# A change to a kernel

A Trainium2 kernel in raw Bass. Each change is traced through the code before it is run; then its result is given, and at the end why.

## The inputs

From the reference program:

~~~python
kernel_name = 'mk_seq_preln_d1_jaxref_r2_fae7c4'
~~~

The reference program's inputs, by name, type and shape:

~~~text
L0_attn_x: float32 [8, 2048, 512]
L0_attn_in_proj_w: float32 [512, 1536]
L0_attn_in_proj_b: float32 [1536]
L0_attn_short_w: float32 [512, 1, 3]
L0_attn_short_b: float32 [512]
L0_attn_fw1: float32 [1, 64]
L0_attn_fb1: float32 [64]
L0_attn_fw2: float32 [64, 128]
L0_attn_fb2: float32 [128]
L0_attn_fw3: float32 [128, 1024]
L0_attn_fb3: float32 [1024]
L0_attn_out_w: float32 [512, 512]
L0_attn_out_b: float32 [512]
L0_ffn_W: float32 [32, 512, 512]
L0_ffn_b: float32 [32, 512]
L0_ffn_ids: int32 [8]
L0_ffn_weights: float32 [8]
~~~

## The kernel

This version passes the check below. Parts that the changes do not touch are left out, as marked.

~~~python
from contextlib import ExitStack
import numpy as np
import concourse.bass as bass
from concourse import mybir
F32 = mybir.dt.float32
F32R = mybir.dt.float32r
I32 = mybir.dt.int32
ALU = mybir.AluOpType
ACT = mybir.ActivationFunctionType
P = 128
B = 8
L = 2048
C = 512
CT = C // P
N1H = P
N2 = L // N1H
N = 2 * L
SLOTS = P
ROWS = 2 * SLOTS
KG = 4
GROUPS = SLOTS // KG
GB = B + 1
NIDS = 8
NADAPT = 32
EPS = 1e-5
SUB = 4
def stage_matrices():
    n1 = np.arange(N1H)[:, None, None]
    n2 = np.arange(N2)[None, :, None]
# ... lines 30 to 33 left out
    s1 = np.zeros((N1H, N2, SLOTS, 2))
    s1[..., 0] = np.cos(ang)
    s1[..., 1] = -np.sin(ang)
    s1[:, :, 0, 0] = 1.0
    s1[:, :, 0, 1] = sign
    s1x = np.zeros((1, SLOTS, 2))
# ... lines 40 to 42 left out
    s1x[0, 0] = [1.0, -1.0]
# ... lines 44 to 92 left out
        "s1": in_groups(s1.reshape(N1H, N2, ROWS), 2).astype(np.float32),
        "s1x": in_groups(s1x.reshape(1, ROWS), 1).astype(np.float32),
# ... lines 95 to 102 left out
def pipelined(eng, outer, tiles, stages):
    fill = max(lag for _, lag in stages)
    def step(i, s, last):
        for stage, lag in stages:
            t = s - lag
            if t >= tiles and not last:
                stage(i + 1, t - tiles)
            elif 0 <= t < tiles:
                stage(i, t)
    for s in range(fill):
        step(0, s, False)
    def one_pass(i, last):
        for s in range(fill, tiles + fill):
            step(i, s, last)
    one_pass(0, False)
    with eng.Fori(1, outer - 1) as i:
        one_pass(i, False)
    one_pass(outer - 1, True)
def old(b, t, n):
    return not (isinstance(b, int) and b * N2 + t < n)
def hyena_adapter_kernel(nc, x, in_w, in_b, short_w, short_b, fw1, fb1, fw2, fb2, fw3, fb3,
                         out_w, out_b, w_ad, b_ad, ids, weights, consts, out):
    ctx = ExitStack()
    spec1 = nc.dram_tensor("spec1", [GB, ROWS * N2, C], F32, kind="Internal").ap()
    spec3 = nc.dram_tensor("spec3", [B, ROWS * N2, C], F32, kind="Internal").ap()
# ... lines 128 to 134 stand in the diff
    def mm3(pe, out_ps, w_hi, w_lo, d_hi, d_lo, first, last):
        pe.matmul(out_ps, w_hi, d_hi, start=first, stop=False)
        pe.matmul(out_ps, w_hi, d_lo, start=False, stop=False)
        return pe.matmul(out_ps, w_lo, d_hi, start=False, stop=last)
    def prep():
        with ExitStack() as st:
            def sb(name, shape, dt=F32):
                return st.enter_context(nc.sbuf_tensor(name, shape, dt))
# ... lines 143 to 148 stand in the diff
            w2s = sb("w2s", [64, P])
            b2c = sb("b2c", [P, 1])
            w3 = sb("w3", [P, 2 * C])
            w3s = sb("w3s", [P, C])
            b3r = sb("b3r", [1, 2 * C])
            b3s = sb("b3s", [1, C])
# ... lines 155 to 188 stand in the diff
            h2_done = sem("p_h2_done")
# ... lines 190 to 375 stand in the diff
                return st.enter_context(nc.sbuf_tensor(name, shape, dt))
            def ps(name):
                return st.enter_context(nc.psum_tensor(name, [P, C], F32))
            s1h = sb("s1h", [P, N2, ROWS], F32R)
            s1l = sb("s1l", [P, N2, ROWS], F32R)
# ... lines 381 to 400 left out
            vh = sb("vh", [P, 2, C], F32R)
# ... lines 402 to 413 stand in the diff
            passed_sp = sem("f_passed_sp")
            hi_split = sem("f_hi_split")
            small_in = sem("f_small_in")
            x_in = [sem(f"f_x_in{i}") for i in range(2)]
# ... lines 418 to 436 left out
            x2_out = sem("f_x2_out")
# ... lines 438 to 443 stand in the diff
                return b * Q + t // SUB
            @block.sync
            def _(sp):
                W3 = 3 * C
                for kt in range(CT):
                    sp.dma_start(raw[:, kt * W3:(kt + 1) * W3], in_w[kt * P:(kt + 1) * P, :]).then_inc(w_in, 16)
                sp.dma_start(bv3[:], in_b.rearrange("(a c) -> a c", a=1).partition_broadcast(P)).then_inc(small_in, 16)
# ... lines 451 to 458 stand in the diff
                    slot = (t // SUB) % 2
                    sp.wait_ge(x_free, group_no(b, t) + 1)
                    sp.dma_start(xg[:, slot], x[b].rearrange("(p n) c -> p n c", n=N2)[:, t:t + SUB, :]).then_inc(x_in[slot], 16)
                def store(b, t):
                    if t == 0:
                        sp.wait_ge(v_done, tile_no(b, 0) + 1)
                        sp.dma_start(first_v[b].rearrange("(a c) -> a c", a=1), v[0:1, 0, :]).then_inc(v0_out, 16)
                    if t % SUB != SUB - 1:
                        return
                    slot = (t // SUB) % 2
                    sp.wait_ge(s_out0, tile_no(b, t) + 1)
                    sp.wait_ge(s_out1, tile_no(b, t) + 1)
                    for j in range(2):
                        sp.dma_start(spec1[b].rearrange("(j p n) c -> j p n c", j=2, n=N2)[j, :, t - SUB + 1:t + 1, :],
                                     s1o[:, slot, j]).then_inc(s_stored[slot], 16)
                def store_x2(b, t):
# ... lines 475 to 477 left out
                    sp.wait_ge(x2_out, tile_no(b, t) + 1)
# ... lines 479 to 497 stand in the diff
                    act.wait_ge(norm_ready, group_no(b, t) + 1)
                    if old(b, t, 2):
                        act.wait_ge(t_ps, tile_no(b, t) - 1)
                    op = act.activation(xn[:, t % 2], xg[:, slot, t % SUB], ACT.Identity,
# ... lines 502 to 522 left out
                def x2_copy(b, t):
# ... lines 524 to 527 left out
                    act.activation(gto[:, slot, :, ct, :], psX[ct % 2][:].rearrange("p (n r) -> p n r", n=SUB),
                                   ACT.Identity, bias=bgc[:, ct:ct + 1]).then_inc(x2_out, 1)
                pipelined(act, B, N2, [(nt_high, 2), (v_high, 3), (norm, 1), (x2_copy, 6), (s_copy, 4)])
            @block.gpsimd
            def _(pool):
# ... lines 533 to 538 stand in the diff
                    if t % SUB:
# ... lines 540 to 556 left out
            def _(pe):
# ... lines 558 to 584 left out
                def stage1(b, t):
                    pe.wait_ge(v_lo, tile_no(b, t) + 1)
                    for j in range(2):
                        if old(b, t, 1):
                            pe.wait_ge((s_out0, s_out1)[j], tile_no(b, t))
                        mm = mm3(pe, psS[j][:], s1h[:, t, j * P:(j + 1) * P], s1l[:, t, j * P:(j + 1) * P],
                                 vh[:, t % 2], vl[:, t % 2], True, True)
                        mm.then_inc(s_ps, 1)
# ... lines 593 to 607 stand in the diff
                        return
                    slot = (t // SUB) % 2
                    n = group_no(b, t)
                    dve.wait_ge(x_in[slot], 16 * (b * (Q // 2) + t // (2 * SUB) + 1))
# ... lines 612 to 627 left out
                def v_bias(b, t):
                    dve.wait_ge(v_ps, tile_no(b, t) + 1)
                    if old(b, t, 2):
                        dve.wait_ge(v_lo, tile_no(b, t) - 1)
# ... lines 632 to 644 stand in the diff
                return st.enter_context(nc.sbuf_tensor(name, shape, dt))
            def ps(name):
                return st.enter_context(nc.psum_tensor(name, [P, C], F32))
# ... lines 648 to 672 left out
            def group(i, t):
                return i * 2 + t // GB
            def data_no(i, t):
                return group(i, t) * B + t % GB - 1
# ... lines 677 to 682 stand in the diff
            def _(sp):
                sp.dma_start(mats[:], consts["mid"]).then_inc(small_in, 16)
                def load(i, t):
                    if t % GB:
                        return
# ... lines 688 to 709 stand in the diff
                def stage2(i, t):
                    par = t // GB
                    if t % GB == 0:
# ... lines 713 to 734 left out
            def _(act):
# ... lines 736 to 754 left out
                def out_copy(i, t):
                    if t % GB == 0:
                        return
                    par, b = t // GB, t % GB - 1
                    act.wait_ge(w_ps, data_no(i, t) + 1)
# ... lines 760 to 766 stand in the diff
                    if t % GB == 0:
                        return
                    par, b = t // GB, t % GB - 1
# ... lines 770 to 801 left out
    def back():
        with ExitStack() as st:
            def sb(name, shape, dt=F32):
                return st.enter_context(nc.sbuf_tensor(name, shape, dt))
            def ps(name):
                return st.enter_context(nc.psum_tensor(name, [P, C], F32))
            s4 = sb("b_s4", [P, 2, N2, P])
            woh = sb("woh", [P, CT, C], F32R)
            wol = sb("wol", [P, CT, C], F32R)
            wfh = sb("wfh", [P, CT, C], F32R)
            wfl = sb("wfl", [P, CT, C], F32R)
            raw = sb("b_raw", [P, CT, C])
            edge = sb("b_edge", [P, 2, N2, C])
            v0 = sb("b_v0", [P, CT, B])
# ... lines 816 to 821 stand in the diff
            xin = sb("b_xin", [P, D, C])
# ... lines 823 to 832 left out
# ... lines 833 to 839 stand in the diff
            psC = [ps("b_psC0"), ps("b_psC1")]
# ... lines 841 to 851 stand in the diff
            g_in = [sem(f"b_g_in{i}") for i in range(2)]
            x_in = [sem(f"b_x_in{i}") for i in range(D)]
# ... lines 854 to 876 left out
            def no(b, t):
                return b * N2 + t
            @block.sync
            def _(sp):
# ... lines 881 to 883 left out
                with nc.allow_non_contiguous_dma(reason="4096 words, once"):
                    for ct in range(CT):
                        sp.dma_start(v0[:, ct], first_v.rearrange("b (c p) -> c p b", p=P)[ct]).then_inc(small_in, 16)
                sp.dma_start(bor[:], out_b.rearrange("(a c) -> a c", a=1).partition_broadcast(P)).then_inc(small_in, 16)
# ... lines 888 to 895 stand in the diff
                    sp.dma_start(fin[:, t % 2], spec3[b].rearrange("(j p n) c -> n p j c", j=2, n=N2)[t]).then_inc(f_in[t % 2], 16)
                def load_gate(b, t):
                    if old(b, t, 2):
# ... lines 899 to 906 left out
            def _(pool):
# ... lines 908 to 923 left out
                def correct(b, t):
# ... lines 925 to 928 left out
                    pool.tensor_tensor(corr[:, t % 2].rearrange("p (c r) -> p c r", c=CT),
                                       edge[:, 0, t].rearrange("p (c r) -> p c r", c=CT),
                                       v0b.to_broadcast([P, CT, P]), ALU.mult).then_inc(corr_step, 1)
                    pool.wait_ge(corr_step, no(b, t) + 1)
# ... lines 933 to 948 stand in the diff
                        act.wait_ge(o_ps, no(b, t) - 1)
                    act.activation(oh[:, t % 2], o[:], ACT.Copy).then_inc(o_hi, 1)
# ... lines 951 to 961 left out
                def store(b, t):
                    act.wait_ge(res_done, no(b, t) + 1)
                    act.dma_start(out[b].rearrange("(p n) c -> n p c", n=N2)[t], res[:, t % 2]).then_inc(out_stored[t % 2], 16)
                pipelined(act, B, N2, [(o_high, 1), (norm, 2), (z_high, 3), (store, 5)])
                for i in range(2):
                    act.wait_ge(out_stored[i], 16 * B * N2 // 2)
# ... lines 968 to 974 stand in the diff
                        pe.wait_ge(a_done, no(b, t) - 1)
                    for ct in range(CT):
                        for j in range(2):
                            mm = pe.matmul(psC[t % 2][:, ct * P:(ct + 1) * P], fin[:, t % 2, j, ct * P:(ct + 1) * P],
# ... lines 979 to 995 left out
                def adapt(b, t):
# ... lines 997 to 999 left out
                    for ct in range(CT):
                        mm = mm3(pe, psF[t % 2][:], zh[:, t % 2, ct * P:(ct + 1) * P], zl[:, t % 2, ct * P:(ct + 1) * P],
                                 wfh[:, ct], wfl[:, ct], ct == 0, ct == CT - 1)
                    mm.then_inc(ff_ps, 1)
# ... lines 1004 to 1012 stand in the diff
# ... lines 1013 to 1039 left out
                def z_low(b, t):
                    dve.wait_ge(z_hi, no(b, t) + 1)
                    dve.tensor_tensor(zl[:, t % 2], psT[t % 2][:], zh[:, t % 2].bitcast(F32), ALU.subtract).then_inc(z_lo, 1)
                def finish(b, t):
                    dve.wait_ge(ff_ps, no(b, t) + 1)
# ... lines 1045 to 1051 stand in the diff
    middle()
# ... lines 1053 to 1056 left out
def kernel(**inputs):
# ... lines 1058 to 1060 left out
    arrays, args, consts = {}, [], {}
    for name in _INS:
        a = np.ascontiguousarray(inputs[name])
        arrays[f"in_{name}_dram"] = a
        args.append(nc.dram_tensor(f"in_{name}_dram", a.shape, mybir.dt.from_np(a.dtype), kind="ExternalInput").ap())
# ... lines 1066 to 1068 left out
        consts[name] = nc.dram_tensor(f"const_{name}_dram", a.shape, mybir.dt.from_np(a.dtype), kind="ExternalInput").ap()
# ... lines 1070 to 1073 left out
~~~

## The check

Each version is built for the chip and then run in the instruction-level simulator with its race detector on. The run must end, and the outputs must be finite and agree with the reference within bounds. A version can fail by a data race, a semaphore race, a deadlock, NaN or inf, wrong values, a read of memory that it has not written, or a refusal by the build. The simulator fills memory that was never written with NaN and refuses most reads of bytes that still belong to an earlier tile. The race detector takes semaphore waits and drains, with what follows from them, as order. Queue order serves between TensorE's matmuls and transposes, except in the row-tile case below; on another engine it does not order a compute instruction's write after an earlier compute instruction's read, whatever the distance. It also counts as data races, when nothing orders them, two engines on one PSUM bank and 32-partition quadrant, reads included; two matmuls from different row tiles of one tiling mode into one bank and quadrant; and two Pool instructions in which different Q7 cores both read or both write the same 16 partitions, the cores being counted from each operand's start partition. A wait on an engine's compute instruction covers its earlier compute instructions. Most reads of SBUF or PSUM bytes last written under another tensor's name are refused, padding included.

## Change 1, to the kernel above

~~~diff
--- before.py
+++ after.py
@@ -128,7 +128,7 @@
     gate_t = nc.dram_tensor("gate_t", [B, N2, P, C], F32, kind="Internal").ap()
     first_v = nc.dram_tensor("first_v", [B, C], F32, kind="Internal").ap()
     edge_f = nc.dram_tensor("edge_f", [2, P, N2 * C], F32, kind="Internal").ap()
-    ad_wt = nc.dram_tensor("ad_wt", [P, CT * C], F32, kind="Internal").ap()
+    ad_mix = nc.dram_tensor("ad_mix", [P, CT, C], F32, kind="Internal").ap()
     ad_bias = nc.dram_tensor("ad_bias", [P, C], F32, kind="Internal").ap()
     def sem(name):
         return ctx.enter_context(nc.semaphore(name))
@@ -143,6 +143,7 @@
             def ps(name):
                 return st.enter_context(nc.psum_tensor(name, [P, C], F32))
             LP = L + 2
+            TQ = L // C
             pos = sb("pos", [64, L])
             w1c = sb("w1c", [64, 1])
             b1c = sb("b1c", [64, 1])
@@ -155,34 +156,31 @@
             b3c = sb("b3c", [P, CT])
             tapr = sb("tapr", [P, 3 * C])
             tapc = sb("tapc", [P, CT, 3])
+            minus_w2 = sb("minus_w2", [P, CT])
             sbc = sb("sbc", [P, CT])
             h1 = sb("h1", [64, L])
             h2 = sb("h2", [P, LP])
             inside = sb("inside", [1, LP])
             H = sb("H", [P, N2 + 2, C])
-            g = H
+            g = sb("g", [P, 2, C])
             gx = sb("gx", [P, 2, C])
+            gy = sb("gy", [P, 2, C])
             g_before = sb("g_before", [1, C])
             s1 = sb("ps1", [P, N2, ROWS])
             s1x = sb("ps1x", [1, ROWS])
-            s1o = sb("s1o", [P, 2, C])
+            s1o = sb("s1o", [P, 2, 2, C])
             ht = sb("ht", [P, L + 1])
             cum = sb("cum", [P, L])
             ones = sb("ones", [P, L])
             edge = sb("edge", [P, N2, P])
             edge2 = sb("edge2", [P, N2, P])
-            ident = sb("pident", [P, P])
-            wsum = sb("wsum", [P, CT, C])
-            wt = sb("wt", [P, CT, C])
-            wload = sb("wload", [P, CT, C])
-            bload = sb("bload", [P, C])
-            bsum = sb("bsum", [P, C])
-            wgt = sb("wgt", [P, NIDS])
-            idst = sb("idst", [1, NIDS], I32)
             pA = [ps("pA0"), ps("pA1")]
-            pB = [ps("pB0"), ps("pB1")]
-            loaded = sem("p_loaded")
-            ids_in = sem("p_ids_in")
+            pT = [ps("pT0"), ps("pT1")]
+            pB = [ps(f"pB{i}") for i in range(4)]
+            net_in = sem("p_net_in")
+            taps_in = sem("p_taps_in")
+            mats_in = sem("p_mats_in")
+            cols_in = sem("p_cols_in")
             zeroed = sem("p_zeroed")
             h1_done = sem("p_h1_done")
             h2_ps = sem("p_h2_ps")
@@ -190,186 +188,177 @@
             sliced = sem("p_sliced")
             H_ps = sem("p_H_ps")
             H_done = sem("p_H_done")
-            tap_step = sem("p_tap_step")
+            tap0 = sem("p_tap0")
+            tap1 = sem("p_tap1")
+            tap2 = sem("p_tap2")
+            tap01 = sem("p_tap01")
             g_done = sem("p_g_done")
+            before_done = sem("p_before_done")
             s1_ps = sem("p_s1_ps")
             s1_out = sem("p_s1_out")
-            s1_stored = sem("p_s1_stored")
+            s1_stored = [sem(f"p_s1_stored{i}") for i in range(2)]
             ht_ps = sem("p_ht_ps")
             ht_done = sem("p_ht_done")
+            neg_done = sem("p_neg_done")
             cum_done = sem("p_cum_done")
             edge_done = sem("p_edge_done")
             edge_stored = sem("p_edge_stored")
-            w_in = sem("p_w_in")
-            w_used = sem("p_w_used")
-            wt_ps = sem("p_wt_ps")
-            wt_done = sem("p_wt_done")
-            ad_stored = sem("p_ad_stored")
             block = st.enter_context(nc.Block())
-            LOADS = 15 * 16
             @block.sync
             def _(sp):
-                sp.dma_start(pos[:], consts["pos"].partition_broadcast(64)).then_inc(loaded, 16)
-                sp.dma_start(w1c[:], fw1.rearrange("a (p b) -> p (a b)", b=1)).then_inc(loaded, 16)
-                sp.dma_start(b1c[:], fb1.rearrange("(p b) -> p b", b=1)).then_inc(loaded, 16)
-                sp.dma_start(w2s[:], fw2).then_inc(loaded, 16)
-                sp.dma_start(b2c[:], fb2.rearrange("(p b) -> p b", b=1)).then_inc(loaded, 16)
-                sp.dma_start(w3[:], fw3).then_inc(loaded, 16)
-                sp.dma_start(b3r[:], fb3.rearrange("(a n) -> a n", a=1)).then_inc(loaded, 16)
-                with nc.allow_non_contiguous_dma(reason="512 words of bias, once"):
-                    sp.dma_start(b3c[:], fb3.rearrange("(c p two) -> p c two", p=P, two=2)[:, :, 1]).then_inc(loaded, 16)
-                    sp.dma_start(tapc[:], short_w.rearrange("(c p) a w -> p c (a w)", p=P)).then_inc(loaded, 16)
-                    sp.dma_start(sbc[:], short_b.rearrange("(c p) -> p c", p=P)).then_inc(loaded, 16)
-                sp.dma_start(tapr[:], short_w.rearrange("(o c) a w -> o (c a w)", o=1).partition_broadcast(P)).then_inc(loaded, 16)
-                sp.dma_start(wgt[:], weights.rearrange("(a n) -> a n", a=1).partition_broadcast(P)).then_inc(loaded, 16)
-                sp.dma_start(ident[:], consts["ident"]).then_inc(loaded, 16)
-                sp.dma_start(s1[:], consts["s1"]).then_inc(loaded, 16)
-                sp.dma_start(s1x[:], consts["s1x"]).then_inc(loaded, 16)
-                sp.dma_start(idst[:], ids.rearrange("(a n) -> a n", a=1)).then_inc(ids_in, 16)
-                sp.wait_ge(ids_in, 16)
-                for k in range(NIDS):
-                    which = sp.value_load(idst[0:1, k:k + 1], min_val=0, max_val=NADAPT - 1)
-                    if k >= 1:
-                        sp.wait_ge(w_used, 2 * k)
-                    sp.dma_start(wload[:], w_ad[bass.ds(which, 1)].rearrange("a (t p) d -> (a p) t d", p=P)).then_inc(w_in, 16)
-                    sp.dma_start(bload[:], b_ad[bass.ds(which, 1)].partition_broadcast(P)).then_inc(w_in, 16)
+                sp.dma_start(pos[:], consts["pos"].partition_broadcast(64)).then_inc(net_in, 16)
+                sp.dma_start(w1c[:], fw1.rearrange("a (p b) -> p (a b)", b=1)).then_inc(net_in, 16)
+                sp.dma_start(b1c[:], fb1.rearrange("(p b) -> p b", b=1)).then_inc(net_in, 16)
+                sp.dma_start(w2s[:], fw2).then_inc(net_in, 16)
+                sp.dma_start(b2c[:], fb2.rearrange("(p b) -> p b", b=1)).then_inc(net_in, 16)
+                sp.dma_start(w3[:], fw3).then_inc(net_in, 16)
+                sp.dma_start(b3r[:], fb3.rearrange("(a n) -> a n", a=1)).then_inc(net_in, 16)
+                sp.dma_start(tapr[:], short_w.rearrange("(o c) a w -> o (c a w)", o=1).partition_broadcast(P)).then_inc(taps_in, 16)
+                sp.dma_start(s1[:], consts["s1"]).then_inc(mats_in, 16)
+                sp.dma_start(s1x[:], consts["s1x"]).then_inc(mats_in, 16)
+                with nc.allow_non_contiguous_dma(reason="words of bias and taps by channel, once"):
+                    sp.dma_start(b3c[:], fb3.rearrange("(c p two) -> p c two", p=P, two=2)[:, :, 1]).then_inc(cols_in, 16)
+                    sp.dma_start(tapc[:], short_w.rearrange("(c p) a w -> p c (a w)", p=P)).then_inc(cols_in, 16)
+                    sp.dma_start(sbc[:], short_b.rearrange("(c p) -> p c", p=P)).then_inc(cols_in, 16)
                 for n2 in range(N2):
                     sp.wait_ge(s1_out, 2 * n2 + 2)
                     for j in range(2):
                         sp.dma_start(spec1[B].rearrange("(j p n) c -> n p j c", j=2, n=N2)[n2][:, j, :],
-                                     s1o[:, j, :]).then_inc(s1_stored, 16)
-                sp.wait_ge(s1_stored, 2 * 16 * N2)
-                sp.wait_ge(wt_done, CT)
-                sp.dma_start(ad_wt, wt[:].rearrange("p t c -> p (t c)")).then_inc(ad_stored, 16)
-                sp.wait_ge(w_used, 2 * NIDS)
-                sp.dma_start(ad_bias, bsum[:]).then_inc(ad_stored, 16)
-                sp.wait_ge(ad_stored, 32)
+                                     s1o[:, n2 % 2, j, :]).then_inc(s1_stored[n2 % 2], 16)
+                for i in range(2):
+                    sp.wait_ge(s1_stored[i], 16 * N2)
+                for ct in range(CT):
+                    sp.wait_ge(edge_done, 2 * ct + 2)
+                    for q, buf in ((0, edge), (1, edge2)):
+                        sp.dma_start(edge_f[q].rearrange("p (n c r) -> c p n r", n=N2, c=CT)[ct], buf[:]).then_inc(edge_stored, 16)
+                sp.wait_ge(edge_stored, 32 * CT)
             @block.gpsimd
             def _(pool):
-                pool.memset(ones[:], 1.0).then_inc(zeroed, 1)
                 pool.memset(inside[:], 1.0).then_inc(zeroed, 1)
-                pool.wait_ge(zeroed, 2)
-                pool.memset(inside[:, 0:1], 0.0).then_inc(zeroed, 1)
-                pool.memset(inside[:, LP - 1:LP], 0.0).then_inc(zeroed, 1)
                 pool.memset(h2[:, 0:1], 0.0).then_inc(zeroed, 1)
                 pool.memset(h2[:, LP - 1:LP], 0.0).then_inc(zeroed, 1)
                 pool.memset(ht[:, L:L + 1], 0.0).then_inc(zeroed, 1)
-                for ct in range(CT):
-                    pool.wait_ge(edge_done, 2 * ct + 2)
-                    for q, buf in ((0, edge), (1, edge2)):
-                        pool.dma_start(edge_f[q].rearrange("p (n c r) -> c p n r", n=N2, c=CT)[ct], buf[:]).then_inc(edge_stored, 16)
-                    pool.wait_ge(edge_stored, 32 * (ct + 1))
+                pool.memset(ones[:], 1.0).then_inc(zeroed, 1)
+                pool.wait_ge(zeroed, 5)
+                pool.memset(inside[:, 0:1], 0.0).then_inc(zeroed, 1)
+                pool.memset(inside[:, LP - 1:LP], 0.0).then_inc(zeroed, 1)
+                tap = tapr[:].rearrange("p (c w) -> p w c", w=3)
+                pool.wait_ge(taps_in, 16)
+                for n2 in range(N2):
+                    pool.wait_ge(H_done, n2 + 3)
+                    if n2 >= 2:
+                        pool.wait_ge(g_done, n2 - 1)
+                    pool.tensor_tensor(gy[:, n2 % 2], H[:, n2 + 2], tap[:, 2], ALU.mult).then_inc(tap2, 1)
             @block.scalar
             def _(act):
-                act.wait_ge(loaded, LOADS)
+                act.wait_ge(net_in, 16 * 7)
                 act.activation(h1[:], pos[:], ACT.Gelu, bias=b1c[:], scale=w1c[:]).then_inc(h1_done, 1)
-                for q in range(L // C):
+                for q in range(TQ):
                     act.wait_ge(h2_ps, q + 1)
                     act.activation(h2[:, 1 + q * C:1 + (q + 1) * C], pA[q % 2][:], ACT.Gelu, bias=b2c[:]).then_inc(h2_done, 1)
-                for e in range(N2 + 2):
-                    act.wait_ge(H_ps, e + 1)
-                    act.activation(H[:, e, :], pA[e % 2][:], ACT.Copy).then_inc(H_done, 1)
+                def s1_copy(n2):
+                    for j in range(2):
+                        act.wait_ge(s1_ps, 2 * n2 + j + 1)
+                        if n2 >= 2:
+                            act.wait_ge(s1_stored[n2 % 2], 32 * (n2 // 2))
+                        act.activation(s1o[:, n2 % 2, j, :], pB[2 * (n2 % 2) + j][:], ACT.Copy).then_inc(s1_out, 1)
+                for e in range(N2 + 4):
+                    if e < N2 + 2:
+                        act.wait_ge(H_ps, e + 1)
+                        act.activation(H[:, e, :], pA[e % 2][:], ACT.Copy).then_inc(H_done, 1)
+                    if e >= 4:
+                        s1_copy(e - 4)
+                act.wait_ge(cols_in, 48)
+                act.activation(minus_w2[:], tapc[:, :, 2], ACT.Copy, scale=-1.0).then_inc(neg_done, 1)
+                act.wait_ge(neg_done, 1)
                 for ct in range(CT):
                     if ct >= 1:
+                        act.wait_ge(cum_done, ct)
                         act.wait_ge(edge_done, 2 * ct)
-                    for q in range(L // C):
-                        act.wait_ge(ht_ps, ct * (L // C) + q + 1)
-                        act.activation(ht[:, q * C:(q + 1) * C], pA[q % 2][:], ACT.Identity,
+                    for q in range(TQ):
+                        act.wait_ge(ht_ps, ct * TQ + q + 1)
+                        act.activation(ht[:, q * C:(q + 1) * C], pT[q % 2][:], ACT.Identity,
                                        bias=b3c[:, ct:ct + 1]).then_inc(ht_done, 1)
-                for n2 in range(N2):
-                    for j in range(2):
-                        act.wait_ge(s1_ps, 2 * n2 + j + 1)
-                        if n2 >= 1:
-                            act.wait_ge(s1_stored, 32 * n2)
-                        act.activation(s1o[:, j, :], pB[j][:], ACT.Copy).then_inc(s1_out, 1)
+                    act.wait_ge(ht_done, (ct + 1) * TQ)
+                    act.wait_ge(zeroed, 7)
+                    if ct >= 1:
+                        act.wait_ge(edge_stored, 32 * ct)
+                    act.activation(edge[:], ht[:, 1:L + 1].rearrange("p (r n) -> p n r", n=N2), ACT.Copy,
+                                   scale=minus_w2[:, ct:ct + 1]).then_inc(edge_done, 1)
+                    act.wait_ge(cum_done, ct + 1)
+                    act.activation(edge2[:], cum[:].rearrange("p (r n) -> p n r", n=N2), ACT.Copy,
+                                   scale=sbc[:, ct:ct + 1]).then_inc(edge_done, 1)
             @block.tensor
             def _(pe):
-                pe.wait_ge(loaded, LOADS)
+                pe.wait_ge(net_in, 16 * 7)
                 pe.wait_ge(h1_done, 1)
-                for q in range(L // C):
+                for q in range(TQ):
                     if q >= 2:
                         pe.wait_ge(h2_done, q - 1)
                     pe.matmul(pA[q % 2][:], w2s[:], h1[:, q * C:(q + 1) * C], start=True, stop=True).then_inc(h2_ps, 1)
-                pe.wait_ge(h2_done, L // C)
+                pe.wait_ge(h2_done, TQ)
                 pe.wait_ge(sliced, 2)
                 pe.wait_ge(zeroed, 7)
-                for e in range(N2 + 2):
-                    if e >= 2:
-                        pe.wait_ge(H_done, e - 1)
-                    cols = slice(e, e + (N1H - 1) * N2 + 1, N2)
-                    pe.matmul(pA[e % 2][:], h2[:, cols], w3s[:], start=True, stop=False)
-                    pe.matmul(pA[e % 2][:], inside[:, cols], b3s[:], start=False, stop=True).then_inc(H_ps, 1)
-                pe.wait_ge(H_done, N2 + 2)
+                def stage1(n2):
+                    edge_row = n2 == N2 - 1
+                    pe.wait_ge(g_done, n2 + 1)
+                    for j in range(2):
+                        bank = pB[2 * (n2 % 2) + j]
+                        if n2 >= 2:
+                            pe.wait_ge(s1_out, 2 * (n2 - 1))
+                        mm = pe.matmul(bank[:], s1[:, n2, j * P:(j + 1) * P], g[:, n2 % 2, :], start=True, stop=not edge_row)
+                        if edge_row:
+                            pe.wait_ge(before_done, 1)
+                            mm = pe.matmul(bank[:], s1x[:, j * P:(j + 1) * P], g_before[:], start=False, stop=True)
+                        mm.then_inc(s1_ps, 1)
+                for e in range(N2 + 4):
+                    if e < N2 + 2:
+                        if e >= 2:
+                            pe.wait_ge(H_done, e - 1)
+                        cols = slice(e, e + (N1H - 1) * N2 + 1, N2)
+                        pe.matmul(pA[e % 2][:], h2[:, cols], w3s[:], start=True, stop=False)
+                        pe.matmul(pA[e % 2][:], inside[:, cols], b3s[:], start=False, stop=True).then_inc(H_ps, 1)
+                    if e == 4:
+                        pe.wait_ge(mats_in, 32)
+                    if e >= 4:
+                        stage1(e - 4)
                 for ct in range(CT):
-                    for q in range(L // C):
-                        n = ct * (L // C) + q
+                    for q in range(TQ):
+                        n = ct * TQ + q
                         if n >= 2:
                             pe.wait_ge(ht_done, n - 1)
-                        pe.matmul(pA[q % 2][:], w3s[:, ct * P:(ct + 1) * P], h2[:, 1 + q * C:1 + (q + 1) * C],
+                        pe.matmul(pT[q % 2][:], w3s[:, ct * P:(ct + 1) * P], h2[:, 1 + q * C:1 + (q + 1) * C],
                                   start=True, stop=True).then_inc(ht_ps, 1)
-                pe.wait_ge(g_done, 2)
-                for n2 in range(N2):
-                    edge_row = n2 == N2 - 1
-                    for j in range(2):
-                        if n2 >= 1:
-                            pe.wait_ge(s1_out, 2 * n2 + j - 1)
-                        mm = pe.matmul(pB[j][:], s1[:, n2, j * P:(j + 1) * P], g[:, n2, :], start=True, stop=not edge_row)
-                        if edge_row:
-                            mm = pe.matmul(pB[j][:], s1x[:, j * P:(j + 1) * P], g_before[:], start=False, stop=True)
-                        mm.then_inc(s1_ps, 1)
-                pe.wait_ge(w_used, 2 * NIDS)
-                pe.wait_ge(H_done, N2 + 2)
-                pe.wait_ge(ht_done, CT * L // C)
-                for d in range(CT):
-                    if d >= 2:
-                        pe.wait_ge(wt_done, d - 1)
-                    for o in range(CT):
-                        mm = pe.transpose(pA[d % 2][:, o * P:(o + 1) * P], wsum[:, o, d * P:(d + 1) * P], ident[:])
-                    mm.then_inc(wt_ps, 1)
             @block.vector
             def _(dve):
-                dve.wait_ge(loaded, LOADS)
+                dve.wait_ge(net_in, 16 * 7)
                 dve.tensor_copy(w3s[:], w3[:].rearrange("p (c two) -> p c two", two=2)[:, :, 1]).then_inc(sliced, 1)
                 dve.tensor_copy(b3s[:], b3r[:].rearrange("p (c two) -> p c two", two=2)[:, :, 1]).then_inc(sliced, 1)
-                dve.wait_ge(H_done, N2 + 2)
+                dve.wait_ge(taps_in, 16)
                 tap = tapr[:].rearrange("p (c w) -> p w c", w=3)
-                steps = 0
-                dve.tensor_tensor(g_before[:], H[0:1, 1, :], tap[0:1, 2, :], ALU.mult).then_inc(g_done, 1)
                 for n2 in range(N2):
-                    dve.tensor_tensor(g[:, n2, :], H[:, n2, :], tap[:, 0, :], ALU.mult).then_inc(tap_step, 1)
-                    for w in (1, 2):
-                        dve.tensor_tensor(gx[:, w - 1, :], H[:, n2 + w, :], tap[:, w, :], ALU.mult).then_inc(tap_step, 1)
-                    steps += 3
-                    for w in (1, 2):
-                        dve.wait_ge(tap_step, steps)
-                        last = dve.tensor_tensor(g[:, n2, :], g[:, n2, :], gx[:, w - 1, :], ALU.add)
-                        last.then_inc(tap_step, 1)
-                        steps += 1
-                    dve.wait_ge(tap_step, steps)
-                dve.sem_inc(g_done, 1)
+                    k = n2 % 2
+                    dve.wait_ge(H_done, n2 + 2)
+                    if n2 >= 2:
+                        dve.wait_ge(s1_ps, 2 * (n2 - 1))
+                    dve.tensor_tensor(g[:, k], H[:, n2], tap[:, 0], ALU.mult).then_inc(tap0, 1)
+                    if n2 >= 2:
+                        dve.wait_ge(tap01, n2 - 1)
+                    dve.tensor_tensor(gx[:, k], H[:, n2 + 1], tap[:, 1], ALU.mult).then_inc(tap1, 1)
+                    dve.wait_ge(tap0, n2 + 1)
+                    dve.wait_ge(tap1, n2 + 1)
+                    dve.tensor_tensor(gx[:, k], g[:, k], gx[:, k], ALU.add).then_inc(tap01, 1)
+                    dve.wait_ge(tap01, n2 + 1)
+                    dve.wait_ge(tap2, n2 + 1)
+                    dve.tensor_tensor(g[:, k], gx[:, k], gy[:, k], ALU.add).then_inc(g_done, 1)
+                    if n2 == 0:
+                        dve.tensor_tensor(g_before[:], H[0:1, 1, :], tap[0:1, 2, :], ALU.mult).then_inc(before_done, 1)
+                dve.wait_ge(zeroed, 7)
                 for ct in range(CT):
-                    dve.wait_ge(ht_done, (ct + 1) * (L // C))
-                    dve.wait_ge(zeroed, 7)
+                    dve.wait_ge(ht_done, (ct + 1) * TQ)
                     if ct >= 1:
-                        dve.wait_ge(edge_stored, 32 * ct)
+                        dve.wait_ge(edge_done, 2 * ct)
                     dve.tensor_tensor_scan(cum[:], ones[:], ht[:, 0:L], 0.0, ALU.mult, ALU.add).then_inc(cum_done, 1)
-                    dve.tensor_scalar(edge[:], ht[:, 1:L + 1].rearrange("p (r n) -> p n r", n=N2), tapc[:, ct, 2:3], -1.0,
-                                      ALU.mult, ALU.mult).then_inc(edge_done, 1)
-                    dve.wait_ge(cum_done, ct + 1)
-                    dve.tensor_scalar(edge2[:], cum[:].rearrange("p (r n) -> p n r", n=N2), sbc[:, ct:ct + 1], None,
-                                      ALU.mult).then_inc(edge_done, 1)
-                for k in range(NIDS):
-                    dve.wait_ge(w_in, 32 * (k + 1))
-                    if k == 0:
-                        dve.tensor_scalar(wsum[:], wload[:], wgt[:, 0:1], None, ALU.mult).then_inc(w_used, 1)
-                        dve.tensor_scalar(bsum[:], bload[:], wgt[:, 0:1], None, ALU.mult).then_inc(w_used, 1)
-                        continue
-                    dve.wait_ge(w_used, 2 * k)
-                    dve.scalar_tensor_tensor(wsum[:], wload[:], wgt[:, k:k + 1], wsum[:], ALU.mult, ALU.add).then_inc(w_used, 1)
-                    dve.scalar_tensor_tensor(bsum[:], bload[:], wgt[:, k:k + 1], bsum[:], ALU.mult, ALU.add).then_inc(w_used, 1)
-                for d in range(CT):
-                    dve.wait_ge(wt_ps, d + 1)
-                    dve.tensor_copy(wt[:, d, :], pA[d % 2][:]).then_inc(wt_done, 1)
     def front():
         with ExitStack() as st:
             def sb(name, shape, dt=F32):
@@ -402,12 +391,25 @@
             vl = sb("vl", [P, 2, C], F32R)
             s1o = sb("fs1o", [P, 2, 2, SUB, C])
             gto = sb("gto", [P, 2, SUB, CT, P])
-            raw = s1o[:].rearrange("p a b c d -> p (a b c d)")
+            raw = s1o[:].rearrange("p a b c d -> p (a b c d)")[:, 0:CT * 3 * C]
+            raw_s1 = gto[:].rearrange("p a n c r -> p (a n c r)")
+            ad_load = sb("ad_load", [P, CT, C])
+            ad_sum = sb("ad_sum", [P, CT, C])
+            adb_load = sb("adb_load", [P, C])
+            adb_sum = sb("adb_sum", [P, C])
+            wgt = sb("wgt", [P, NIDS])
+            idst = sb("idst", [1, NIDS], I32)
             psT = [ps("psT0"), ps("psT1")]
             psV = [ps("psV0"), ps("psV1")]
             psS = [ps("psS0"), ps("psS1")]
             psX = [ps("psX0"), ps("psX1")]
             w_in = sem("f_w_in")
+            s1_in = sem("f_s1_in")
+            ids_in = sem("f_ids_in")
+            ad_in = sem("f_ad_in")
+            ad_clear = sem("f_ad_clear")
+            ad_used = sem("f_ad_used")
+            ad_stored = sem("f_ad_stored")
             w_split = sem("f_w_split")
             power_set = sem("f_power_set")
             passed = sem("f_passed")
@@ -438,6 +440,7 @@
             x2_stored = [sem(f"f_x2_stored{i}") for i in range(2)]
             block = st.enter_context(nc.Block())
             Q = N2 // SUB
+            MIX = CT + 1
             def tile_no(b, t):
                 return b * N2 + t
             def group_no(b, t):
@@ -451,8 +454,19 @@
                 with nc.allow_non_contiguous_dma(reason="512 words of bias, once"):
                     sp.dma_start(bgc[:], in_b.rearrange("(c p w) -> p c w", p=P, w=3)[:, :, 2]).then_inc(small_in, 16)
                 sp.dma_start(ident[:], consts["ident"]).then_inc(small_in, 16)
-                sp.wait_ge(w_split, 2)
-                sp.dma_start(raw[:, 0:N2 * ROWS], consts["s1"].rearrange("p n r -> p (n r)")).then_inc(w_in, 16)
+                sp.dma_start(raw_s1, consts["s1"].rearrange("p n r -> p (n r)")).then_inc(s1_in, 16)
+                sp.dma_start(wgt[:], weights.rearrange("(a n) -> a n", a=1).partition_broadcast(P)).then_inc(ids_in, 16)
+                sp.dma_start(idst[:], ids.rearrange("(a n) -> a n", a=1)).then_inc(ids_in, 16)
+                sp.wait_ge(ids_in, 32)
+                def load_adapter(b, t):
+                    if t != 1:
+                        return
+                    which = sp.value_load(idst[0:1, b:b + 1] if isinstance(b, int) else idst[0:1, bass.ds(b, 1)],
+                                          min_val=0, max_val=NADAPT - 1)
+                    if old(b, t, N2):
+                        sp.wait_ge(ad_used, MIX * b)
+                    sp.dma_start(ad_load[:], w_ad[bass.ds(which, 1)].rearrange("a (t p) d -> (a p) t d", p=P)).then_inc(ad_in, 16)
+                    sp.dma_start(adb_load[:], b_ad[bass.ds(which, 1)].partition_broadcast(P)).then_inc(ad_in, 16)
                 def load_x(b, t):
                     if t % SUB:
                         return
@@ -479,19 +493,23 @@
                     sp.sem_inc(passed_sp, 1)
                     sp.dma_start(gate_t[b].rearrange("n p c -> p n c")[:, t - SUB + 1:t + 1, :],
                                  gto[:, slot].rearrange("p n c r -> p n (c r)")).then_inc(x2_stored[slot], 16)
-                pipelined(sp, B, N2, [(load_x, 0), (store, 8), (store_x2, 10)])
+                pipelined(sp, B, N2, [(load_x, 0), (load_adapter, 4), (store, 8), (store_x2, 10)])
+                sp.wait_ge(ad_used, MIX * B)
+                sp.dma_start(ad_mix, ad_sum[:]).then_inc(ad_stored, 16)
+                sp.dma_start(ad_bias, adb_sum[:]).then_inc(ad_stored, 16)
+                sp.wait_ge(ad_stored, 32)
                 for slot in range(2):
                     sp.wait_ge(s_stored[slot], 16 * 2 * B * Q // 2)
                     sp.wait_ge(x2_stored[slot], 16 * B * Q // 2)
                 sp.wait_ge(v0_out, 16 * B)
             @block.scalar
             def _(act):
-                wraw = raw[:, 0:CT * 3 * C].rearrange("p (k c w) -> p k c w", k=CT, w=3)
+                wraw = raw.rearrange("p (k c w) -> p k c w", k=CT, w=3)
                 act.wait_ge(w_in, 16 * CT)
                 act.activation(wvh[:], wraw[:, :, :, 0], ACT.Copy).then_inc(hi_split, 1)
                 act.activation(wgh[:], wraw[:, :, :, 2], ACT.Copy).then_inc(hi_split, 1)
-                act.wait_ge(w_in, 16 * (CT + 1))
-                act.activation(s1h[:].rearrange("p n r -> p (n r)"), raw[:, 0:N2 * ROWS], ACT.Copy).then_inc(hi_split, 1)
+                act.wait_ge(s1_in, 16)
+                act.activation(s1h[:].rearrange("p n r -> p (n r)"), raw_s1, ACT.Copy).then_inc(hi_split, 1)
                 act.wait_ge(small_in, 48)
                 def norm(b, t):
                     slot = (t // SUB) % 2
@@ -533,6 +551,8 @@
                 pool.memset(power[:], -0.5).then_inc(power_set, 1)
                 pool.memset(eps[:], EPS).then_inc(power_set, 1)
                 pool.memset(minus[:], -1.0).then_inc(power_set, 1)
+                pool.memset(ad_sum[:], 0.0).then_inc(ad_clear, 1)
+                pool.memset(adb_sum[:], 0.0).then_inc(ad_clear, 1)
                 pool.wait_ge(w_split, 3)
                 pool.wait_ge(power_set, 3)
                 def scalars(b, t):
@@ -593,15 +613,16 @@
                 pipelined(pe, B, N2, [(turn, 2), (project_v, 3), (project_x2, 6), (stage1, 4)])
             @block.vector
             def _(dve):
-                wraw = raw[:, 0:CT * 3 * C].rearrange("p (k c w) -> p k c w", k=CT, w=3)
+                wraw = raw.rearrange("p (k c w) -> p k c w", k=CT, w=3)
                 dve.wait_ge(hi_split, 2)
                 dve.tensor_tensor(wvl[:], wraw[:, :, :, 0], wvh[:].bitcast(F32), ALU.subtract).then_inc(w_split, 1)
                 dve.tensor_tensor(wgl[:], wraw[:, :, :, 2], wgh[:].bitcast(F32), ALU.subtract).then_inc(w_split, 1)
                 dve.wait_ge(hi_split, 3)
-                dve.tensor_tensor(s1l[:].rearrange("p n r -> p (n r)"), raw[:, 0:N2 * ROWS],
+                dve.tensor_tensor(s1l[:].rearrange("p n r -> p (n r)"), raw_s1,
                                   s1h[:].rearrange("p n r -> p (n r)").bitcast(F32), ALU.subtract).then_inc(w_split, 1)
                 dve.wait_ge(w_split, 3)
                 dve.wait_ge(small_in, 48)
+                dve.wait_ge(ids_in, 32)
                 dve.sem_inc(x_free, 2)
                 def moments(b, t):
                     if t % SUB:
@@ -632,13 +653,24 @@
                     if t == 2:
                         dve.wait_ge(v0_out, 16 * (b + 1))
                     dve.tensor_tensor(v[:, t % 2], psV[t % 2][:], bvr, ALU.add).then_inc(v_done, 1)
+                def mix(b, t):
+                    if t % SUB and t != 2:
+                        return
+                    k = 1 if t == 2 else t // SUB + (t > 2)
+                    dve.wait_ge(ad_in, 32 * (b + 1))
+                    dve.wait_ge(ad_clear, 2)
+                    if old(b, t, 1):
+                        dve.wait_ge(ad_used, MIX * b + k)
+                    w = wgt[:, b:b + 1] if isinstance(b, int) else wgt[:, bass.ds(b, 1)]
+                    src, dst = (adb_load[:], adb_sum[:]) if t == 2 else (ad_load[:, t // SUB], ad_sum[:, t // SUB])
+                    dve.scalar_tensor_tensor(dst, src, w, dst, ALU.mult, ALU.add).then_inc(ad_used, 1)
                 def s_copy(b, t):
                     slot = (t // SUB) % 2
                     dve.wait_ge(s_ps, 2 * tile_no(b, t) + 2)
                     if t % SUB == 0 and old(b, t, 2 * SUB):
                         dve.wait_ge(s_stored[slot], 32 * (b * (Q // 2) + t // (2 * SUB)))
                     dve.tensor_copy(s1o[:, slot, 1, t % SUB], psS[1][:]).then_inc(s_out1, 1)
-                pipelined(dve, B, N2, [(nt_low, 2), (v_bias, 3), (moments, 0), (s_copy, 4)])
+                pipelined(dve, B, N2, [(nt_low, 2), (v_bias, 3), (moments, 0), (s_copy, 4), (mix, 8)])
     def middle():
         with ExitStack() as st:
             def sb(name, shape, dt=F32):
@@ -677,6 +709,11 @@
             def kind(m, i, t):
                 first = isinstance(i, int) and i == 0 and t < GB
                 return mats[:, m if first else m + 4, :]
+            def rows_of(spec_dram, g):
+                by_group = spec_dram.rearrange("b (g p) c -> g p b c", p=P)
+                if isinstance(g, int):
+                    return by_group[g]
+                return by_group[bass.ds(g, 1)].rearrange("g p b c -> (g p) b c")
             def early(i, t, first_groups=2):
                 return isinstance(i, int) and i == 0 and t // GB < first_groups
             @block.sync
@@ -688,22 +725,8 @@
                     par = t // GB
                     if not early(i, t):
                         sp.wait_ge(z_ps, (group(i, t) - 1) * B)
-                    sp.dma_start(xin[:, par], spec1.rearrange("b (g p) c -> g p b c", p=P)[group(i, t)]
-                                 if isinstance(i, int) else
-                                 spec1.rearrange("b (g p) c -> g p b c", p=P)[bass.ds(group(i, t), 1)].rearrange(
-                                     "g p b c -> (g p) b c")).then_inc(x_in[par], 16)
-                def store(i, t):
-                    if t % GB != GB - 1:
-                        return
-                    par = t // GB
-                    sp.wait_ge(w_out, data_no(i, t) + 1)
-                    sp.dma_start(spec3.rearrange("b (g p) c -> g p b c", p=P)[group(i, t)]
-                                 if isinstance(i, int) else
-                                 spec3.rearrange("b (g p) c -> g p b c", p=P)[bass.ds(group(i, t), 1)].rearrange(
-                                     "g p b c -> (g p) b c"), wo[:, par]).then_inc(stored[par], 16)
-                pipelined(sp, GROUPS // 2, T, [(load, 0), (store, 2)])
-                for par in range(2):
-                    sp.wait_ge(stored[par], 16 * GROUPS // 2)
+                    sp.dma_start(xin[:, par], rows_of(spec1, group(i, t))).then_inc(x_in[par], 16)
+                pipelined(sp, GROUPS // 2, T, [(load, 0)])
             @block.tensor
             def _(pe):
                 pe.wait_ge(small_in, 16)
@@ -760,7 +783,15 @@
                     if b == 0 and not early(i, t):
                         act.wait_ge(stored[par], 16 * i)
                     act.activation(wo[:, par, b, :], psW[b % 2][:], ACT.Copy).then_inc(w_out, 1)
-                pipelined(act, GROUPS // 2, T, [(spectrum, 0), (swap, 0), (out_copy, 3)])
+                def store(i, t):
+                    if t % GB != GB - 1:
+                        return
+                    par = t // GB
+                    act.wait_ge(w_out, data_no(i, t) + 1)
+                    act.dma_start(rows_of(spec3, group(i, t)), wo[:, par]).then_inc(stored[par], 16)
+                pipelined(act, GROUPS // 2, T, [(spectrum, 0), (swap, 0), (out_copy, 3), (store, 4)])
+                for par in range(2):
+                    act.wait_ge(stored[par], 16 * GROUPS // 2)
             @block.gpsimd
             def _(pool):
                 def cross_part(i, t):
@@ -816,6 +847,7 @@
             bor = sb("bor", [P, C])
             bfr = sb("bfr", [P, C])
             ident = sb("b_ident", [P, P])
+            ad_raw = sb("b_ad_raw", [P, CT, C])
             D = 4
             fin = sb("b_fin", [P, 2, 2, C])
             gin = sb("b_gin", [P, 2, CT, P])
@@ -833,7 +865,7 @@
             eps = sb("b_eps", [P, 1])
             minus = sb("b_minus", [P, 1])
             z = sb("b_z", [P, 2, C])
-            yb = sb("b_yb", [P, 2, C])
+            yb = sb("b_yb", [P, D, C])
             zh = sb("b_zh", [P, 2, C], F32R)
             zl = sb("b_zl", [P, 2, C], F32R)
             res = sb("b_res", [P, 2, C])
@@ -841,11 +873,14 @@
             psO = [ps("b_psO0"), ps("b_psO1")]
             psT = [ps("b_psT0"), ps("b_psT1")]
             psF = [ps("b_psF0"), ps("b_psF1")]
+            turned = [psC[0], psC[1], psO[0], psO[1]]
             small_in = sem("b_small_in")
             power_set = sem("b_power_set")
             passed = sem("b_passed")
             passed_pool = sem("b_passed_pool")
             raw_in = sem("b_raw_in")
+            ad_in = sem("b_ad_in")
+            ad_turned = sem("b_ad_turned")
             hi_split = sem("b_hi_split")
             lo_split = sem("b_lo_split")
             f_in = [sem(f"b_f_in{i}") for i in range(2)]
@@ -888,8 +923,7 @@
                 sp.dma_start(bfr[:], ad_bias).then_inc(small_in, 16)
                 sp.dma_start(ident[:], consts["ident"]).then_inc(small_in, 16)
                 sp.dma_start(raw[:], out_w.rearrange("(k p) c -> p k c", p=P)).then_inc(raw_in, 16)
-                sp.wait_ge(lo_split, 1)
-                sp.dma_start(raw[:], ad_wt.rearrange("p (k c) -> p k c", k=CT)).then_inc(raw_in, 16)
+                sp.dma_start(ad_raw[:], ad_mix).then_inc(ad_in, 16)
                 def load_conv(b, t):
                     if old(b, t, 2):
                         sp.wait_ge(c_ps, no(b, t) - 1)
@@ -933,16 +967,17 @@
                     pool.tensor_tensor(corr[:, t % 2], corr[:, t % 2], edge[:, 1, t], ALU.add).then_inc(corr_done, 1)
                 def bias_y(b, t):
                     pool.wait_ge(y_done, no(b, t) + 1)
-                    if old(b, t, 2):
-                        pool.wait_ge(res_done, no(b, t) - 1)
-                    pool.tensor_tensor(yb[:, t % 2], y[:, t % 2], bfr[:], ALU.add).then_inc(yb_done, 1)
-                pipelined(pool, B, N2, [(scalars, 2), (bias_y, 2), (correct, 0)])
+                    if old(b, t, D):
+                        pool.wait_ge(res_done, no(b, t) - D + 1)
+                    pool.tensor_tensor(yb[:, t % D], y[:, t % 2], bfr[:], ALU.add).then_inc(yb_done, 1)
+                pipelined(pool, B, N2, [(scalars, 2), (correct, 0), (bias_y, 2)])
             @block.scalar
             def _(act):
                 act.wait_ge(raw_in, 16)
                 act.activation(woh[:], raw[:], ACT.Copy).then_inc(hi_split, 1)
-                act.wait_ge(raw_in, 32)
-                act.activation(wfh[:], raw[:], ACT.Copy).then_inc(hi_split, 1)
+                for d in range(CT):
+                    act.wait_ge(ad_turned, d + 1)
+                    act.activation(wfh[:, d], turned[d][:], ACT.Copy).then_inc(hi_split, 1)
                 def o_high(b, t):
                     act.wait_ge(o_done, no(b, t) + 1)
                     if old(b, t, 2):
@@ -968,7 +1003,12 @@
             @block.tensor
             def _(pe):
                 pe.wait_ge(small_in, 16 * 10)
-                pe.wait_ge(lo_split, 2)
+                pe.wait_ge(ad_in, 16)
+                for d in range(CT):
+                    for ot in range(CT):
+                        mm = pe.transpose(turned[d][:, ot * P:(ot + 1) * P], ad_raw[:, ot, d * P:(d + 1) * P], ident[:])
+                    mm.then_inc(ad_turned, 1)
+                pe.wait_ge(lo_split, 1 + CT)
                 def conv(b, t):
                     pe.wait_ge(f_in[t % 2], 16 * (b * (N2 // 2) + t // 2 + 1))
                     if old(b, t, 2):
@@ -1004,9 +1044,11 @@
                 pipelined(pe, B, N2, [(conv, 1), (project, 2), (turn, 3), (adapt, 4)])
             @block.vector
             def _(dve):
-                for k, (hi, lo) in enumerate(((woh, wol), (wfh, wfl))):
-                    dve.wait_ge(hi_split, k + 1)
-                    dve.tensor_tensor(lo[:], raw[:], hi[:].bitcast(F32), ALU.subtract).then_inc(lo_split, 1)
+                dve.wait_ge(hi_split, 1)
+                dve.tensor_tensor(wol[:], raw[:], woh[:].bitcast(F32), ALU.subtract).then_inc(lo_split, 1)
+                for d in range(CT):
+                    dve.wait_ge(hi_split, d + 2)
+                    dve.tensor_tensor(wfl[:, d], turned[d][:], wfh[:, d].bitcast(F32), ALU.subtract).then_inc(lo_split, 1)
                 def bias_x(b, t):
                     dve.wait_ge(x_in[t % D], 16 * (b * (N2 // D) + t // D + 1))
                     dve.tensor_tensor(xin[:, t % D], xin[:, t % D], bor[:], ALU.add).then_inc(xb_done, 1)
@@ -1045,7 +1087,7 @@
                     dve.wait_ge(yb_done, no(b, t) + 1)
                     if old(b, t, 2):
                         dve.wait_ge(out_stored[t % 2], 16 * (b * (N2 // 2) + t // 2))
-                    dve.tensor_tensor(res[:, t % 2], psF[t % 2][:], yb[:, t % 2], ALU.add).then_inc(res_done, 1)
+                    dve.tensor_tensor(res[:, t % 2], psF[t % 2][:], yb[:, t % D], ALU.add).then_inc(res_done, 1)
                 pipelined(dve, B, N2, [(bias_x, 0), (gate, 1), (o_low, 1), (residual, 2), (z_low, 3), (finish, 4)])
     prep()
     front()
~~~

### Trace

**Step 1, the diff by hunk.**
- DRAM: `ad_wt` becomes `ad_mix` [P, CT, C].
- prep buffers: `g`, `gx`, `gy` get two slots, `s1o` gets two slots, `minus_w2` is new. PSUM is `pA`×2, `pT`×2, `pB`×4. Adapter buffers leave, and `loaded` splits into four semaphores.
- prep engines: H, taps and stage 1 are interleaved. Pool makes `gy`, ACT makes `edge`/`edge2`, SP stores them.
- front: `raw_s1` lies over `gto`. Adapter mixing is added: `load_adapter`, `mix`, `ad_*` semaphores.
- middle: `store` moves from SP to ACT with lag 4, and `rows_of` is new.
- back: `ad_raw`, `turned` over psC/psO, `yb` with D slots, Pool stage order, split counts.

**Step 2, prep loads.** `net_in` gets pos, w1c, b1c, w2s, b2c, w3, b3r: 7×16, and the waits say `16 * 7`. `mats_in` gets two and the wait is 32. `cols_in` gets three and the wait is 48. `taps_in` gets one. Every reader waits for its own: Pool and DVE for `taps_in`, ACT for `cols_in`, PE for `mats_in` at e=4.

**Step 3, prep PSUM and space.** 2+2+4 banks make exactly 8. SBUF adds `g` 4 KiB, `gy` 4 KiB, `s1o` 4 KiB and removes wsum, wt, wload (24 KiB) plus bload and bsum, so it shrinks.

**Step 4, prep tap pipeline.** Are two slots of `g` safe?
- n2=0: DVE waits `H_done` 2 and writes g[0], gx[0]. It waits tap0 and tap1 at 1, adds into gx, waits tap01 1 and tap2 1, then writes g[0]. Pool waits `H_done` 3 before reading H[2].
- n2=2: DVE waits `s1_ps` 2, so both matmuls of tile 0 have read g[0]. PE had waited `g_done` 1, so the last DVE read of gx[0] is ordered too. Pool waits `g_done` 1 before rewriting gy[0].
- n2=15: Pool waits `H_done` 18, and 18 H copies exist. DVE waits `s1_ps` 28.

`g_before` reads H[1] after `H_done` 2, and PE waits `before_done` before the edge row. No gap.

**Step 5, prep PE and ACT order.** PE at e=4 issues H matmul 4 and then stage1(0), needing `g_done` 1, which needs H copies 0 to 2; ACT gives these before it blocks in s1_copy(0) at e=4. Tile 2 uses banks 0 and 1 after `s1_out` 2. At e=19, stage1(15) meets s1_copy(15). ACT for n2=2 waits `s1_stored[0]` 32, the two DMAs of tile 0. The last SP wait is 256 per slot: 8 tiles × 32. pA is reused after `H_done` e-1. No cycle appears.

**Step 6, prep edges.** ct=0: ACT fills ht from pT and waits `ht_done` 4 and `zeroed` 7. It writes edge, waits `cum_done` 1, then writes edge2. ct=1: ht is rewritten after `cum_done` 1 and `edge_done` 2. DVE rewrites cum after `edge_done` 2. ACT rewrites edge after `edge_stored` 32. SP issues ct's DMAs after `edge_done` 2ct+2 and ends at 128. Is the value the same? ht·w2·(-1) becomes ht·(-w2), and `neg_done` is waited. Copy with a [P,1] scale fits the Trainium skill's ScalarE page: func(scale·in+bias) with pointer operands. `zeroed`: five increments, a wait for 5, then two more.

**Step 7, front aliases.** `raw` takes 6144 of 8192 elements of s1o. `raw_s1` is 2·4·4·128 = 4096 = N2·ROWS. Can x2_copy overwrite gto while DVE or ACT still reads `raw_s1`? DVE waits `hi_split` 3, writes s1l, waits `w_split` 3, and only then does `x_free` 2. load_x waits on `x_free`, and every tile follows from that. The chain covers both reads, and those of `raw`.

**Step 8, mix arithmetic.** MIX=5. t=0→k 0, t=2→1, t=4→2, 8→3, 12→4. b=0,t=0 needs no wait, and later calls wait `ad_used` 5b+k, which is exactly the previous count. This covers accumulation into `ad_sum` across b. `ad_clear` 2 orders Pool's memsets. `ad_in` 32(b+1) is both DMAs of b. The next pair is issued after `ad_used` 5b, so the two pairs never mix. The final wait is 40, then both stores and `ad_stored` 32.

**Step 9, does load_adapter block SP in a cycle?** SP reaches load_adapter(b,1) at relative s=5 and waits for mix(b-1,12), DVE relative s=4. At s=4 DVE needs load_x(b,4), issued at SP s=4, and for s_copy(b,0) the store of (b-1,11), issued at SP relative s=3. v_bias(b,2), which needs `v0_out` from SP s=8, is at DVE s=5, after the mix. The margin is one step, and it holds. The DVE fill growing to 8 only shifts which pass emits a tile; `t >= tiles` passes b+1 correctly.

**Step 10, dynamic operands.** `wgt[:, bass.ds(b, 1)]` and `idst[0:1, bass.ds(b, 1)]` put a register into SBUF addresses on DVE and in value_load. For SP b is i+1 (2 to 7 in the loop), for DVE i (1 to 6); both stay inside 8 columns. Both tiles are guarded by `ids_in` 32. The Trainium skill's SBUF page speaks of start addresses held in a register, so the form exists; whether value_load takes it is not shown.

**Step 11, front space.** The growth is about 20 KiB. The printed large tiles sum to roughly 155 KiB before it, and lines are left out, so no total can be formed; no overflow is visible.

**Step 12, middle.** store(i,8) comes at s=12 and store(i,17) at s=21. out_copy(i+1,1) waits `stored[0]` 16(i+1) and out_copy(i+1,10) `stored[1]`, both after their issue on ACT. The DMA waits `w_out` of all its group's copies. The end waits are 256 each. SP with lag 0 has fill 0 and covers all 18 steps.

**Step 13, back adapter.** turned[d][:, ot] is the transpose of ad_raw[:, ot, d-block], giving d on partitions, as `adapt` needs. DVE reads bank d after `hi_split` d+2, after ACT's read; ACT is then in another bank. PE waits `lo_split` 5 before conv reuses psC. hi_split reaches 5.

**Step 14, back yb.** Slot t%4 was last read by tile no-4, and the wait is `res_done` no-3. finish reads t%D. Moving `correct` ahead of bias_y loses bias_y's wait before it; corr's own guard is in left-out lines 925 to 928. Space grows 12 KiB; the printed tiles reach about 177 KiB, leaving some 30 KiB for the unseen ones.

**Step 15, weighing.** No printed line gives a race or a cycle. The riskiest new access is the reload of `ad_load`, closed by `sp.wait_ge(ad_used, MIX * b)`. What remains is the register-indexed SBUF operands and back's space. The forecast is a pass.

Verdict before the run: it passes the check (chance of passing: 77 in 100).

### Result

The version passed the check.

## Why change 1 passed

A near version deadlocked:

~~~text
DeadlockException: Deadlock detected!
simulate(): machine quiescent with 8 timeline(s) still parked — deadlock:
  Core 0: DVE waits for SP, SP waits for DVE.
  The program has branches, so an instruction said to be still to come may never run.
  Core 0: DVE is stuck at I-4477 (TensorTensor, kernel.py:655): f_v0_out (Sem153) is 16 and must be >= 32. SP I-867 (DMACopy, kernel.py:479) would add 16, but comes 10 instructions after I-12344, where SP is stuck; 1 more instruction would add to it.
[cut]
~~~

From that version to this one:

~~~diff
--- before.py
+++ after.py
@@ -671,5 +671,5 @@
                         dve.wait_ge(s_stored[slot], 32 * (b * (Q // 2) + t // (2 * SUB)))
                     dve.tensor_copy(s1o[:, slot, 1, t % SUB], psS[1][:]).then_inc(s_out1, 1)
-                pipelined(dve, B, N2, [(nt_low, 2), (v_bias, 3), (moments, 0), (s_copy, 4), (mix, 9)])
+                pipelined(dve, B, N2, [(nt_low, 2), (v_bias, 3), (moments, 0), (s_copy, 4), (mix, 8)])
     def middle():
         with ExitStack() as st:
~~~

The tightest spot is the ring between SP and the vector engine in front(). SP runs `load_adapter` at lag 4, so for adapter b it meets `sp.wait_ge(ad_used, MIX * b)` at relative step 5. That count needs the last mix of adapter b-1, t=12. SP issues the `first_v` copy that feeds `v0_out` only in `store(b, 0)`, step 8. The vector engine waits for it in `v_bias(b, 2)`, step 2+3=5.

With `(mix, 8)`, mix(b-1, 12) falls at 12+8-16=4, one step before that `v_bias`. What the vector engine waits for up to that mix comes from SP work no later than step 4, such as `load_x(b, 4)` and the store of (b-1, 11) at step 3.

With lag 9 it falls at step 5, where `v_bias` stands earlier in the stage list. The message fits b=1: `f_v0_out` is 16 and must be 32 = 16*(1+1), and the DMA that would add 16 comes after the place where SP is stuck. That place is likely the `ad_used` wait for 5; the message does not name it. Both engines issue in program order, so each waits behind its own blocked instruction. The rule comes from the code's stage order and the message.

On a chip. No chip run of this version is shown, and a pass in the simulator leaves that open.

The trace in hindsight. The forecast was right. Step 9 decided it: it found the `ad_used` and `v0_out` ring and its margin of one step, which the near version's deadlock confirms.

Step 11 is false in "The printed large tiles sum to roughly 155 KiB before it": the printed front declarations are s1h 16, s1l 16, vh 4, vl 4, s1o 32 and gto 16, together 88 KiB. The rest have no printed shape.

Step 15 called the `ad_load` reload closed by its wait. That holds for the data, while the same wait is the one that can close the ring.

The pass settles that the register-indexed operands of step 10 build, and that front and back fit. Step 14 leaned on left-out lines for `corr`; the pass shows no race there in the simulator.

To carry over. When a stage is added to software pipelines on two engines that wait on each other, compute the relative step of each wait and of its producer, wrapping into the next pass. At an equal step, read the order in the stage list.
